# A change to a kernel

A Trainium2 kernel in raw Bass. Each change is traced through the code before it is run; then its result is given, and at the end why.

## The inputs

The reference program's inputs, by name, type and shape:

~~~text
x: float32 [4, 32, 128, 128]
L0_conv_filters: float32 [24, 2, 15, 15]
L0_conv_w1: float32 [32, 768]
L0_conv_b1: float32 [32]
L1_conv_weight: float32 [32, 32, 5, 5]
L2_conv_w1: float32 [32, 128]
L2_conv_b1: float32 [128]
L2_conv_w2: float32 [128, 288]
L2_conv_b2: float32 [288]
L3_conv_weights1: float32 [32, 32, 16, 16]
~~~

## The kernel

This version passes the check below. Parts that the changes do not touch are left out, as marked.

~~~python
import itertools
import math
from contextlib import ExitStack
import numpy as np
import concourse.bass as bass
from concourse import mybir
from concourse.alu_op_type import AluOpType as ALU
F32 = mybir.dt.float32
F16 = mybir.dt.float16
ACT = mybir.ActivationFunctionType
AX = mybir.AxisListType
ABSMAX = bass.bass_isa.ReduceOp.absmax
B, C, H, W = 4, 32, 128, 128
P = 128
HR, WR = H // 2, W // 2
NPIX = HR * WR
SO = 24
KF = 15
TINY = 1e-30
# ... lines 20 to 31 left out
CQ = C // 2
# ... lines 33 to 43 left out
CHUNK = 512
NCH = NPIX // CHUNK
K1 = 9
K2 = 4
TAPS = 9
TILES = 8
PR1, PC1 = HR + 3, WR + 4
FIRST_ROWS = 19
MODES = 16
TILES0 = 3
MARKS = 6
ORDER = (2, 0, 1)
AHEAD = 2 * MARKS
X_RE, X_IM, Y_RE, C_HALF, C_ALL, Y_IM = range(1, MARKS + 1)
PRODUCTS = ((0, 0), (0, 1), (1, 0))
# ... lines 59 to 62 left out
UNITS = 4
COPIES = 4
SEAM = 5
# ... lines 66 to 74 stand in the diff
            return stack.enter_context(nc.sbuf_tensor(name, shape, dt))
        def sem(name):
            return es.enter_context(nc.semaphore(name))
        X = sb("X", [P, B * NPIX])
# ... lines 79 to 91 left out
        rstd = sb("rstd", [P, B])
        shift = sb("shift", [P, B])
# ... lines 94 to 98 left out
        wmax = sb("wmax", [P, 2])
        w1max = sb("w1max", [P, CQ, UNITS])
        frec32 = sb("frec32", [P, 2, C])
# ... lines 102 to 110 stand in the diff
        sqr = sb("sqr", [P, TILES0, CHUNK], F32, s0)
        sqi = sb("sqi", [P, TILES0, CHUNK], F32, s0)
        mag = sb("mag", [P, TILES0, CHUNK], F32, s0)
        mhl = sb("mhl", [P, 2, 2, TILES0, CHUNK], F16, s0)
        patch = sb("patch", [P, 2, 3, TWIDE], F16, s0)
# ... lines 116 to 121 left out
        PH = sb("PH", [P, 2, 2, PR1, PC1], F16, s1)
# ... lines 123 to 131 left out
        W2 = sb("W2", [P, K2 * 4, C], F32, s2)
        W2h = sb("W2h", [P, B, K2, P], F16, s2)
        W2l = sb("W2l", [P, B, K2, P], F16, s2)
# ... lines 135 to 168 stand in the diff
        pw = es.enter_context(nc.psum_tensor("pw", [P, CHUNK], F32))
        w1s = wload[:, 0:CQ * UNITS * C].rearrange("p (q n) -> p q n", q=CQ)
        py16 = py[:, :, :].bitcast(F16)
        fws = sqr[:, :, :].rearrange("p t n -> p (t n)")[:, 0:2 * FSLOTS * C].rearrange("p (a g m) -> p a g m", a=2, m=C)
        re_bank = [pc[:, 0, :], pc[:, 1, :]]
        odd_bank = [pc[:, 2, :], pc[:, 3, :]]
        c_bank = [pn[:, :], pw[:, :]]
        n0 = CQ * UNITS * C
# ... lines 177 to 195 left out
        def cc(name):
            at, n = CONST_AT[name]
            return cst[:, at:at + n]
# ... lines 199 to 255 left out
        norm_ready = sem("norm_ready")
# ... lines 257 to 261 left out
        tile_out = sem("tile_out")
# ... lines 263 to 265 left out
        pool_ready = sem("pool_ready")
        hid_sum = sem("hid_sum")
# ... lines 268 to 288 stand in the diff
        v_chain = sem("v_chain")
        p_chain = sem("p_chain")
        INJOB = 4
        LASTJOB = INJOB + 2 * B
# ... lines 293 to 311 left out
        TILES_BEFORE = [TILES * k for k in range(2 * B + 1)]
        def reflect(engine, rows, link, top=True, bottom=True):
# ... lines 314 to 327 left out
        def _(sp):
# ... lines 329 to 450 left out
            for b in range(2, B):
                sp.wait_ge(x1_part, NCH * (b - 1))
                sp.dma_start(xin[b % 2], xn[:, b * NPIX:(b + 1) * NPIX]).then_inc(xn_in[b % 2], 16)
# ... lines 454 to 479 stand in the diff
        @block.gpsimd
        def _(gp):
            steps = [0]
            def link(ins):
                steps[0] += 1
                ins.then_inc(p_chain, 1)
                gp.wait_ge(p_chain, steps[0])
# ... lines 487 to 494 left out
            gp.wait_ge(fmax_ready, 1)
            nc.gpsimd.partition_all_reduce(fall[:, :], fmax[:, :], P, ABSMAX).then_inc(fall_ready, 1)
            gp.wait_ge(wmax_ready, 1)
            nc.gpsimd.partition_all_reduce(wall[:, 0:1], wmax[:, 0:1], P, ABSMAX).then_inc(wall_ready, 1)
            def rows(n, parts, i):
# ... lines 500 to 577 left out
            for b in range(2):
                gp.wait_ge(xn_in[b], 16 * NCH)
                for n in range(NCH):
                    gp.wait_ge(w1x_ready, (NG - 2) * CQ + b * NCH + n + 1)
                    xc = X[:, b * NPIX + n * CHUNK:b * NPIX + (n + 1) * CHUNK]
# ... lines 583 to 586 left out
            def low_part(k):
                layer, b = JOBS[k]
                s = k % 2
                if k > 0:
                    gp.wait_ge(hi_done, 2 * (k + 1))
                    nc.gpsimd.tensor_tensor(PH[:, s, 1, 1:1 + HR, 1:1 + WR],
                                            t32[:, :].rearrange("p (r w) -> p r w", w=WR),
                                            PH[:, s, 0, 1:1 + HR, 1:1 + WR], ALU.subtract).then_inc(lo_done, 1)
                rows = PH[:, s, :, :, :]
                if k == 0 or k >= B + 2:
                    return
                if layer == 2:
                    link(nc.gpsimd.memset(rows[:, :, 0:1, :], 0.0))
                    link(nc.gpsimd.memset(rows[:, :, 1 + HR:PR1, :], 0.0))
                    link(nc.gpsimd.memset(rows[:, :, :, 0:1], 0.0))
                    nc.gpsimd.memset(rows[:, :, :, 1 + WR:PC1], 0.0).then_inc(bordered, 1)
                    return
                gp.wait_ge(lo_done, k + 1)
                reflect(nc.gpsimd, rows, link).then_inc(bordered, 1)
# ... lines 606 to 612 stand in the diff
                act.wait_ge(var_ready, j + 1)
                nc.scalar.activation(std[:, 0:n], var[:, 0:n], ACT.Sqrt).then_inc(std_ready, 1)
            root(0, 1)
            act.wait_ge(norm_ready, 1)
            act.wait_ge(zeros_set, 2)
            raw = X[:, 0:BLOCK[0][1] * W].rearrange("p (r w t) -> p r w t", t=2, w=WR)
            nc.scalar.activation(area(0, 0, 0, WR), raw[:, :, :, 0], ACT.Identity, bias=shift[:, 0:1],
                                 scale=rstd[:, 0:1]).then_inc(first_hi, 1)
            act.wait_ge(first_diff, 1)
            nc.scalar.activation(area(1, 0, 0, DWID), diff, ACT.Identity, scale=rstd[:, 0:1]).then_inc(first_hi, 1)
            nc.scalar.activation(area(2, 0, 0, WR), diff1, ACT.Identity, scale=rstd[:, 0:1]).then_inc(first_hi, 1)
            act.wait_ge(wrec_ready, 1)
            for i, (to, w) in enumerate(zip(by_kind(w1hl[:, :, 0, :]), by_kind(w1s))):
                nc.scalar.activation(to, w, ACT.Identity, scale=w1col[:, i:i + 1]).then_inc(w1_hi, 1)
# ... lines 627 to 677 left out
            def high_part(k):
# ... lines 679 to 688 left out
                parts = ((0, FIRST_ROWS - 1, hi_first), (FIRST_ROWS - 1, HR, hi_done)) if k == 0 else ((0, HR, hi_done), )
                for r0, r1, signal in parts:
                    nc.scalar.activation(PH[:, k % 2, 0, 1 + r0:1 + r1, 1:1 + WR],
                                         xb[:, r0 * WR:r1 * WR].rearrange("p (r w) -> p r w", w=WR),
                                         ACT.Identity, bias=sh, scale=r).then_inc(signal, 1)
                if k:
                    nc.scalar.activation(t32[:, :], xb, ACT.Identity, bias=sh, scale=r).then_inc(hi_done, 1)
            high_part(0)
            root(INJOB, 1)
            act.wait_ge(norm_ready, INJOB + 1)
            for b in range(2, B):
                xb = X[:, b * NPIX:(b + 1) * NPIX]
                nc.scalar.activation(xb, xb, ACT.Identity, bias=shift[:, b:b + 1],
                                     scale=rstd[:, b:b + 1]).then_inc(in_done, 1)
            for k in range(1, 2 * B):
                high_part(k)
# ... lines 705 to 714 stand in the diff
            def link(ins):
                steps[0] += 1
                ins.then_inc(v_chain, 1)
                ve.wait_ge(v_chain, steps[0])
            def batch_stats(b, loaded=None):
                for i in range(NCH):
                    if loaded is not None and i % (NCH // 4) == 0:
                        ve.wait_ge(loaded[i // (NCH // 4)], 16)
# ... lines 723 to 733 left out
            def finish_norm(j, n, done=None, first=0):
                r, sh = rstd[:, first:first + n], shift[:, first:first + n]
                if 1 <= j <= 3:
                    ve.wait_ge(sums_in[j - 1], 32 if j == 3 else 16)
                    m = 4 if j == 2 else 8
                    to = red[:, 0:n, :].rearrange("p n s -> p (n s)")
                    link(nc.vector.tensor_reduce(to, gath[:, 0:2 * n * m].rearrange("p (m s) -> p s m", m=m),
                                                 AX.X, ALU.add))
                    link(nc.vector.tensor_scalar(to, to, 1.0 / m, None, ALU.mult))
                else:
                    ve.wait_ge(group_sums, j + 1)
                    link(nc.vector.tensor_copy(red[:, 0:n, :].rearrange("p n s -> p (n s)"), pn[:, 0:2 * n]))
                link(nc.vector.tensor_tensor(var[:, 0:n], red[:, 0:n, 0], red[:, 0:n, 0], ALU.mult))
                link(nc.vector.tensor_tensor(var[:, 0:n], red[:, 0:n, 1], var[:, 0:n], ALU.subtract))
                nc.vector.tensor_scalar(var[:, 0:n], var[:, 0:n], 0.0, EPS, ALU.max, ALU.add).then_inc(var_ready, 1)
                ve.wait_ge(std_ready, j + 1)
                link(nc.vector.reciprocal(r, std[:, 0:n]))
                ins = nc.vector.scalar_tensor_tensor(sh, red[:, 0:n, 0], -1.0, r, ALU.mult, ALU.mult)
                if done is None:
                    link(ins)
                else:
                    ins.then_inc(done, 1)
# ... lines 756 to 974 left out
                nc.vector.tensor_scalar(hid[:, :], pw[:, 8:9], cc("vb1"), 0.0, ALU.add, ALU.max).then_inc(hid_ready, 1)
            def filters(b):
                ve.wait_ge(k_sum, b + 1)
                link(nc.vector.tensor_tensor(k9[:, :], pw[:, 16:16 + TAPS], cc("vb2"), ALU.add))
# ... lines 979 to 991 left out
                flat = W2[:, :, :].rearrange("p n c -> p (n c)")
                fh = W2h[:, b, :, :].rearrange("p s m -> p (s m)")
                link(nc.vector.tensor_copy(fh, flat))
                nc.vector.tensor_tensor(W2l[:, b, :, :].rearrange("p s m -> p (s m)"), flat, fh,
                                        ALU.subtract).then_inc(filters_ready, 1)
            def evict(k, i0, i1):
                layer, b = JOBS[k]
                scale = lscale[:, 0:1] if layer == 1 else kscale[:, b:b + 1]
                for i in range(i0, i1):
                    ve.wait_ge(tile_done, TILES_BEFORE[k] + i + 1)
# ... lines 1002 to 1007 left out
                    for n, (acc, ps, to) in enumerate(todo):
                        ins = nc.vector.scalar_tensor_tensor(xb[to, :], acc[ps, :], scale[to, :], xb[to, :],
                                                             ALU.mult, ALU.add)
                        if n == len(todo) // 2 - 1:
                            link(ins)
# ... lines 1013 to 1018 stand in the diff
                layer, b = JOBS[k]
                at = b * NPIX + i * CHUNK
                ve.wait_ge(tile_out, FREE + TILES_BEFORE[k] + i + 1)
                ins = nc.vector.bn_stats(out_stats(b)[:, i, :] if layer == 1 else bst[:, i, :], X[:, at:at + CHUNK])
                if layer == 1:
                    ins.then_inc(x2_stat, 1)
                return ins
            for k in range(2 * B):
# ... lines 1027 to 1052 left out
                    filters(FILTER_IMAGE[k])
                last = tile_stats(k, NCH - 1)
                if JOBS[k][0] == 2:
# ... lines 1056 to 1154 stand in the diff
            nc.tensor.sem_inc(tile_out, FREE)
            nc.tensor.sem_inc(square_done, 2)
# ... lines 1157 to 1163 stand in the diff
                                       mom[:, 0:n, :].rearrange("p n s -> p (n s)"), start=True, stop=True)
                if pooled:
                    ins = nc.tensor.matmul(pn[:, 2:4], cc("channel"), mom[:, 0:1, :].rearrange("p n s -> p (n s)"),
                                           start=True, stop=True)
                ins.then_inc(group_sums, 1)
# ... lines 1169 to 1172 left out
                last = nc.tensor.matmul(pw[:, i:i + 1], frows[0:1, i, :], cc("one")[0:1, :], start=True, stop=True)
# ... lines 1174 to 1176 left out
            def zeros(to, start, stop):
                return nc.tensor.matmul(to, zero16[:, :], zero16[:, :].unsqueeze(1).broadcast_to([P, 4, P]),
                                        start=start, stop=stop)
# ... lines 1180 to 1344 left out
            for k in range(2 * B):
# ... lines 1346 to 1358 left out
                tiles(k, 5, 1)
                tiles(k, 6, 2)
# ... lines 1361 to 1419 stand in the diff
        at += n
    return where, at
CONST_AT, CONST_COLS = _const_columns()
def _shape_constants():
    p = np.arange(P)
    chan, ph = p % C, p // C
    parts = {}
# ... lines 1427 to 1438 left out
    for q in range(4):
        for s in range(K2):
            for a in range(2):
                for e in range(2):
                    dy = 2 * (s // 2) + q // 2 - (2 - a) + 1
                    dx = 2 * (s % 2) + q % 2 - (2 - e) + 1
# ... lines 1445 to 1467 stand in the diff
def _row_pairs(v):
    v = v.reshape(B, C, 2, YH, 2, W).transpose(1, 2, 4, 0, 3, 5)
    return np.ascontiguousarray(v).reshape(P, B * NPIX)
def _filters(f):
    out = np.zeros((P, 2, FSLOTS, 2, C), f.dtype)
# ... lines 1473 to 1478 left out
        for kt in range(2):
# ... lines 1480 to 1495 left out
    one = w.reshape(C, C, SO).transpose(1, 2, 0)
# ... lines 1497 to 1521 left out
def kernel(x, L0_conv_filters, L0_conv_w1, L0_conv_b1, L1_conv_weight, L2_conv_w1, L2_conv_b1, L2_conv_w2,
# ... lines 1523 to 1526 left out
    parts = _shape_constants()
    parts["b1"] = np.tile(np.asarray(L0_conv_b1), 4)[:, None]
    parts["vb1"] = np.asarray(L2_conv_b1)[:, None]
    parts["vb2"] = np.tile(np.asarray(L2_conv_b2).reshape(C, TAPS), (4, 1))
# ... lines 1531 to 1537 stand in the diff
        "xn": _phases(x),
        "fw": _filters(np.asarray(L0_conv_filters)),
        "w1": _mix(np.asarray(L0_conv_w1)),
        "lw": _blocks(np.asarray(L1_conv_weight)),
        "v1": np.ascontiguousarray(L2_conv_w1),
        "v2": np.ascontiguousarray(np.tile(np.asarray(L2_conv_w2).reshape(P, C, TAPS).transpose(0, 2, 1),
                                           (1, 1, 4))).reshape(P, TAPS * P),
# ... lines 1545 to 1559 stand in the diff
~~~

## The check

Each version is built for the chip and then run in the instruction-level simulator with its race detector on. The run must end, and the outputs must be finite and agree with the reference within bounds. A version can fail by a data race, a semaphore race, a deadlock, NaN or inf, wrong values, a read of memory that it has not written, or a refusal by the build. The simulator fills memory that was never written with NaN and refuses most reads of bytes that still belong to an earlier tile.

## Change 1, to the kernel above

~~~diff
--- before.py
+++ after.py
@@ -66,9 +66,12 @@
 CHUNKS = ((0, 4), (4, 8), (8, 16), (16, 24), (24, 32))
 FREE = 10
 TT = NPIX // P
-IBAS = 4
-INVERSE = [(b, n) for n0, n1 in ((0, IBAS), (IBAS, NCH)) for b in range(B) for n in range(n0, n1)]
-def build(nc, xt, xn, fw, w1, lw, v1, v2, w3, w3n, const, basis, ibasis, out):
+WIDE = 3 * 4 * CHUNK
+GROUPS = NCH
+ACT_TILES = (0, 1, 3)
+BLOCKS = 4
+INVERSE = [(2 * p + b, 2 * g + c) for p in range(2) for g in range(BLOCKS) for c in range(2) for b in range(2)]
+def build(nc, xt, xn, fw, w1, lw, v1, v2, w3, w3n, const, trig, rows_f, rows_i, out):
     es = ExitStack()
     with es:
         def sb(name, shape, dt=F32, stack=es):
@@ -102,9 +105,13 @@
         w1col = sb("w1col", [P, 2])
         wall = sb("wall", [P, 2])
         wrec = sb("wrec", [P, 2])
-        wload = sb("wload", [P, (IBAS - 1) * 4 * CHUNK])
+        wload = sb("wload", [P, WIDE])
         HL = sb("HL", [P, TILES0 * AREA * ROW + 16], F16)
         mv3 = sb("mv3", [P, B, 2])
+        w3max = sb("w3max", [P, 5])
+        w3all = sb("w3all", [P, 1])
+        w3rec = sb("w3rec", [P, 1])
+        oscale = sb("oscale", [P, 1])
         zero16 = sb("zero16", [P, P], F16)
         s0 = ExitStack()
         HL1 = sb("HL1", [P, TILES0 * AREA1 * ROW + 16], F16, s0)
@@ -135,34 +142,32 @@
         s2.close()
         s1.close()
         s3 = ExitStack()
+        rowi = sb("rowi", [P, BLOCKS, 2, 8, 2, P], F16, s3)
         G = sb("G", [P, 2, B * C], F32, s3)
         XX = sb("XX", [P, 2, B, 2, C], F32, s3)
-        WW = sb("WW", [P, 2, C, 2, C], F32, s3)
         R = sb("R", [P, 2, B, C], F32, s3)
-        LL = sb("LL", [P, 2, 2, 4, C], F32, s3)
-        LLhl = sb("LLhl", [P, B, 2, 4, 4 * C], F16, s3)
-        w3max = sb("w3max", [P, 1], F32, s3)
-        w3all = sb("w3all", [P, 1], F32, s3)
-        w3rec = sb("w3rec", [P, 1], F32, s3)
-        oscale = sb("oscale", [P, 1], F32, s3)
-        ident16 = sb("ident16", [P, P], F16, s3)
+        RH = sb("RH", [P, 2, 2, B * C], F16, s3)
         s4 = ExitStack()
-        WL = sb("WL", [P, 2, 2, C * C], F32, s4)
-        xg = sb("xg", [P, 2, B, P], F32, s4)
-        xhl = sb("xhl", [P, 2, 2, B * P], F16, s4)
+        xg = sb("xg", [P, B, CHUNK], F32, s4)
+        xhl = sb("xhl", [P, 2, 2, B, CHUNK], F16, s4)
         xT = sb("xT", [P, 2, 2 * B * P], F16, s4)
+        Z = sb("Z", [P, 2, 2, CHUNK], F16, s4)
         s4.close()
-        prod = sb("prod", [P, 2, C, 2 * C], F32, s3)
+        prod = sb("prod", [P, 2, 2, C, 2 * C], F32, s3)
+        V = sb("V", [P, BLOCKS, 2, CHUNK], F16, s3)
         s3.close()
         def by_kind(v):
             n = v.shape[2] // UNITS
             return [v[:, :, u0 * n:u1 * n] for u0, u1 in ((0, 2), (2, 4))]
         hl_flat = HL[:, :].bitcast(F32)
         xin = [hl_flat[:, 0:NPIX], wload[:, 0:NPIX]]
-        ibas = [v.bitcast(F16).rearrange("p (h m n) -> p h m n", h=2, m=4)
-                for v in [hl_flat[:, 0:4 * CHUNK]]
-                + [wload[:, i * 4 * CHUNK:(i + 1) * 4 * CHUNK] for i in range(IBAS - 1)]]
-        bas = hl_flat[:, 4 * CHUNK:8 * CHUNK].bitcast(F16).rearrange("p (s h n) -> p s h n", s=4, h=2)
+        WL = wload[:, 0:4 * C * C].rearrange("p (k t n) -> p k t n", k=2, t=2)
+        rowf = wload[:, 4 * C * C:WIDE].bitcast(F16).rearrange("p (s t h m) -> p s t h m", s=2, t=4, h=2)
+        WW = hl_flat[:, 0:4 * C * C].rearrange("p (k o t i) -> p k o t i", k=2, o=C, t=2)
+        trig_at = HL[:, 8 * C * C:8 * C * C + 256 + 4 * 256 + P]
+        colf = trig_at[:, 0:256].rearrange("p (r e h n) -> p r e h n", r=2, e=2, h=2)
+        coli = trig_at[:, 256:1280].rearrange("p (e h n) -> p e h n", e=2, h=2)
+        ident16 = trig_at[:, 1280:1280 + P]
         pc = es.enter_context(nc.psum_tensor("pc", [P, 4, CHUNK], F32))
         py = es.enter_context(nc.psum_tensor("py", [P, 2, CHUNK], F32))
         pn = es.enter_context(nc.psum_tensor("pn", [P, CHUNK], F32))
@@ -268,21 +273,30 @@
         hid_ready = sem("hid_ready")
         k_sum = sem("k_sum")
         w3_in = sem("w3_in")
-        bas_in = [sem(f"bas_in{i}") for i in range(4)]
-        ibas_in = [sem(f"ibas_in{i}") for i in range(IBAS)]
+        trig_in = sem("trig_in")
+        rowf_in = [sem(f"rowf_in{i}") for i in range(2)]
+        rowi_in = [sem(f"rowi_in{i}") for i in range(BLOCKS)]
         w3max_ready = sem("w3max_ready")
         w3all_ready = sem("w3all_ready")
-        ident_ready = sem("ident_ready")
-        xg_norm = sem("xg_norm")
+        ww_ready = sem("ww_ready")
         xg_hi = sem("xg_hi")
         xg_ready = sem("xg_ready")
         xT_done = sem("xT_done")
-        xT_out = sem("xT_out")
-        spec_tile = sem("spec_tile")
-        spec_done = sem("spec_done")
+        xT_act = sem("xT_act")
+        xT_dve = sem("xT_dve")
+        col_tile = sem("col_tile")
+        z_hi = sem("z_hi")
+        z_lo = sem("z_lo")
+        row_group = sem("row_group")
         G_ready = sem("G_ready")
         Gn_ready = sem("Gn_ready")
-        LL_ready = sem("LL_ready")
+        XX_ready = sem("XX_ready")
+        prod_ready = sem("prod_ready")
+        reduced = sem("reduced")
+        R_ready = sem("R_ready")
+        v_done = sem("v_done")
+        v_hi = sem("v_hi")
+        v_lo = sem("v_lo")
         inv_done = sem("inv_done")
         inv_out = sem("inv_out")
         saved = sem("saved")
@@ -454,26 +468,23 @@
             sp.wait_ge(y_out, NG + 1)
             sp.dma_start(v1s[:, :], v1).then_inc(v_in, 16)
             sp.dma_start(v2s[:, :, :].rearrange("p t m -> p (t m)"), v2).then_inc(v_in, 16)
+            def row_table(q):
+                sp.dma_start(rowf[:, q % 2, :, :, :].rearrange("p t h m -> p (t h m)"), rows_f[q]).then_inc(rowf_in[q % 2], 16)
             sp.wait_ge(x1_done, 2)
-            for s in range(4):
-                sp.dma_start(bas[:, s, :, :].rearrange("p h n -> p (h n)"), basis[s]).then_inc(bas_in[s], 16)
-            for s in range(IBAS):
-                sp.dma_start(ibas[s].rearrange("p h m n -> p (h m n)"), ibasis[s]).then_inc(ibas_in[s], 16)
-            sp.wait_ge(tile_out, FREE + TILES_BEFORE[2 * B])
             for kt in range(2):
                 sp.dma_start(WL[:, kt, 0, :], w3[kt]).then_inc(w3_in, 16)
                 sp.dma_start(WL[:, kt, 1, :], w3n[kt]).then_inc(w3_in, 16)
-            with sp.Fori(1, TT // 4) as t4:
-                for s in range(4):
-                    sp.wait_ge(spec_tile, 4 * t4 + (s - 3))
-                    sp.dma_start(bas[:, s, :, :].rearrange("p h n -> p (h n)"),
-                                 basis[bass.ds(4 * t4 + s, 1)].rearrange("o p n -> (o p) n")
-                                 ).then_inc(bas_in[s], 16)
+            sp.dma_start(trig_at, trig).then_inc(trig_in, 16)
+            row_table(0)
+            row_table(1)
+            sp.wait_ge(tile_out, FREE + TILES_BEFORE[2 * B])
+            for g in range(BLOCKS):
+                sp.dma_start(rowi[:, g, :, :, :, :].rearrange("p k n h m -> p (k n h m)"), rows_i[g]).then_inc(rowi_in[g], 16)
+            for q in range(2, GROUPS):
+                sp.wait_ge(row_group, q - 1)
+                row_table(q)
             for i, (b, n) in enumerate(INVERSE):
                 sp.wait_ge(inv_out, i + 1)
-                if b == B - 1 and n + IBAS < NCH:
-                    sp.dma_start(ibas[n].rearrange("p h m n -> p (h m n)"), ibasis[n + IBAS]
-                                 ).then_inc(ibas_in[n], 16)
                 cols = slice(b * NPIX + n * CHUNK, b * NPIX + (n + 1) * CHUNK)
                 sp.dma_start(out[:, cols], X[:, cols]).then_inc(saved, 16)
             sp.wait_ge(saved, 16 * len(INVERSE))
@@ -606,7 +617,22 @@
             for k in range(2 * B):
                 low_part(k)
             gp.wait_ge(w3max_ready, 1)
-            nc.gpsimd.partition_all_reduce(w3all[:, :], w3max[:, :], P, ABSMAX).then_inc(w3all_ready, 1)
+            nc.gpsimd.partition_all_reduce(w3all[:, :], w3max[:, 4:5], P, ABSMAX).then_inc(w3all_ready, 1)
+            for kt in range(2):
+                a = WL[:, kt, 0, :].rearrange("p (o i) -> p o i", i=C)
+                n = WL[:, kt, 1, :].rearrange("p (o i) -> p o i", i=C)
+                nc.gpsimd.tensor_tensor(WW[:, kt, :, 0, :], a, n, ALU.add).then_inc(ww_ready, 1)
+                nc.gpsimd.tensor_tensor(WW[:, kt, :, 1, :], a, n, ALU.subtract).then_inc(ww_ready, 1)
+            gp.wait_ge(ww_ready, 4)
+            gp.wait_ge(XX_ready, 4)
+            for b in range(1, B):
+                if b >= 2:
+                    gp.wait_ge(reduced, 2 * (b - 1))
+                for kt in range(2):
+                    nc.gpsimd.tensor_tensor(
+                        prod[:, b % 2, kt, :, :], WW[:, kt, :, :, :].rearrange("p o t i -> p o (t i)"),
+                        XX[:, kt, b, :, :].rearrange("p t i -> p (t i)").unsqueeze(1).broadcast_to([P, C, 2 * C]),
+                        ALU.mult).then_inc(prod_ready, 1)
         @block.scalar
         def _(act):
             def root(j, n):
@@ -705,10 +731,39 @@
                 if 2 <= k < B + 2:
                     root(job(k + 2), 1)
             root(LASTJOB, B)
-            with act.Fori(0, TT // 2) as t2:
-                for s in range(2):
-                    act.wait_ge(xT_done, 2 * t2 + (s + 1 + 2))
-                    nc.scalar.activation(xT[:, s, :], py16[:, s, :], ACT.Identity).then_inc(xT_out, 1)
+            act.wait_ge(norm_ready, LASTJOB + 1)
+            def high_chunk(q, b):
+                if b == 0 and q >= 2:
+                    act.wait_ge(xT_done, 4 * (q - 1))
+                nc.scalar.activation(xhl[:, q % 2, 0, b, :], X[:, b * NPIX + q * CHUNK:b * NPIX + (q + 1) * CHUNK],
+                                     ACT.Identity, bias=shift[:, b:b + 1], scale=rstd[:, b:b + 1]).then_inc(xg_hi, 1)
+            def columns_high(q):
+                act.wait_ge(col_tile, 4 * (q + 1))
+                if q >= 2:
+                    act.wait_ge(row_group, q - 1)
+                nc.scalar.activation(Z[:, q % 2, 0, :], pc[:, q % 4, :], ACT.Identity).then_inc(z_hi, 1)
+            for b in range(B):
+                high_chunk(0, b)
+            for q in range(GROUPS):
+                for n, tt in enumerate(ACT_TILES):
+                    t = 4 * q + tt
+                    act.wait_ge(xT_done, t + 1)
+                    if t >= 2:
+                        act.wait_ge(col_tile, t - 1)
+                    nc.scalar.activation(xT[:, t % 2, :], py16[:, t % 2, :], ACT.Identity).then_inc(xT_act, 1)
+                    if n == 0 and q >= 1:
+                        columns_high(q - 1)
+                    if q + 1 < GROUPS:
+                        high_chunk(q + 1, n)
+                if q + 1 < GROUPS:
+                    high_chunk(q + 1, B - 1)
+            columns_high(GROUPS - 1)
+            for p in range(2):
+                for g in range(BLOCKS):
+                    act.wait_ge(v_done, 4 * p + g + 1)
+                    if p == 1:
+                        act.wait_ge(inv_done, 4 * (g + 1))
+                    nc.scalar.activation(V[:, g, 0, :], py[:, g % 2, :], ACT.Identity).then_inc(v_hi, 1)
         @block.vector
         def _(ve):
             steps = [0]
@@ -1013,6 +1068,15 @@
                     ins.then_inc(tile_out, 1)
                     if i > 0:
                         tile_stats(k, i - 1)
+                    if k == 2 * B - 2 and i % 2 == 1:
+                        weight_max(i // 2)
+            def weight_max(i):
+                if i == 0:
+                    ve.wait_ge(w3_in, 64)
+                link(nc.vector.tensor_reduce(w3max[:, i:i + 1], WL[:, i // 2, i % 2, :], AX.X, ALU.max,
+                                             apply_absolute_value=True))
+                if i == 3:
+                    nc.vector.tensor_reduce(w3max[:, 4:5], w3max[:, 0:4], AX.X, ALU.max).then_inc(w3max_ready, 1)
             def out_stats(b):
                 return bstx[:, b * NCH:(b + 1) * NCH, :] if b < B - 1 else bst[:, NCH:2 * NCH, :]
             def tile_stats(k, i):
@@ -1056,99 +1120,95 @@
                     link(last)
                     link(nc.vector.bn_aggr(mv3[:, JOBS[k][1], :], bst[:, 0:NCH, :].rearrange("p n s -> p (n s)")))
             moments_of(mv3, B)
-            finish_norm(LASTJOB, B)
-            nc.vector.tensor_copy(ident16[:, :], cc("ident")).then_inc(ident_ready, 1)
-            for part, (t0, t1) in enumerate([(0, 4), (4, 8), (8, 11), (11, TT // 2)]):
-                with ve.Fori(t0, t1) as t2:
-                    for s in range(2):
-                        ve.wait_ge(xT_done, 2 * t2 + (s + 1))
-                        for b in range(B):
-                            last = nc.vector.tensor_scalar(
-                                xg[:, s, b, :], X[:, bass.ds(t2 * (2 * P) + (b * NPIX + s * P), P)],
-                                rstd[:, b:b + 1], shift[:, b:b + 1], ALU.mult, ALU.add)
-                        last.then_inc(xg_norm, 1)
-                        ve.wait_ge(xg_norm, 2 * t2 + (s + 1))
-                        tile = xg[:, s, :, :].rearrange("p b n -> p (b n)")
-                        nc.vector.tensor_copy(xhl[:, s, 0, :], tile).then_inc(xg_hi, 1)
-                        ve.wait_ge(xg_hi, 2 * t2 + (s + 1))
-                        nc.vector.tensor_tensor(xhl[:, s, 1, :], tile, xhl[:, s, 0, :],
-                                                ALU.subtract).then_inc(xg_ready, 1)
-                if part == 0:
-                    ve.wait_ge(w3_in, 64)
-                    nc.vector.tensor_reduce(w3max[:, :], WL[:, :, :, :].rearrange("p k t n -> p (k t n)"), AX.X,
-                                            ALU.max, apply_absolute_value=True).then_inc(w3max_ready, 1)
-                elif part == 1:
-                    ve.wait_ge(w3all_ready, 1)
-                    link(nc.vector.tensor_scalar(w3all[:, :], w3all[:, :], TINY, None, ALU.max))
-                    nc.vector.tensor_scalar(oscale[:, :], w3all[:, :], 1.0 / H, None, ALU.mult)
-                    link(nc.vector.reciprocal(w3rec[:, :], w3all[:, :]))
-                    link(nc.vector.tensor_scalar(w3rec[:, :], w3rec[:, :], 0.5, None, ALU.mult))
-                if part >= 2:
-                    kt = part - 2
-                    a = WL[:, kt, 0, :].rearrange("p (o i) -> p o i", i=C)
-                    n = WL[:, kt, 1, :].rearrange("p (o i) -> p o i", i=C)
-                    nc.vector.tensor_tensor(WW[:, kt, :, 0, :], a, n, ALU.add)
-                    link(nc.vector.tensor_tensor(WW[:, kt, :, 1, :], a, n, ALU.subtract))
-            ve.wait_ge(spec_done, 1)
-            cosw = cc("cosw").rearrange("p (k g) -> p k g", k=2)
-            sinw = cc("sinw").rearrange("p (k g) -> p k g", k=2)
-            for sgn in range(2):
-                tab = sinw if sgn else cosw
-                for g in range(4):
-                    for kt in range(2):
-                        gk = G[:, kt, :].rearrange("p (b c) -> p b c", b=B)
-                        acc = pc[:, 2 * sgn + kt, :].rearrange("p (b g c) -> p b g c", b=B, g=4)
-                        if sgn == 0 and g == 0:
-                            ins = nc.vector.tensor_scalar(gk, acc[:, :, g, :], tab[:, kt, g:g + 1], None, ALU.mult)
-                        else:
-                            ins = nc.vector.scalar_tensor_tensor(gk, acc[:, :, g, :], tab[:, kt, g:g + 1], gk,
-                                                                 ALU.mult, ALU.add)
-                        if sgn == 1 and g == 3:
-                            ins.then_inc(G_ready, 1)
-                    if not (sgn == 1 and g == 3):
-                        link(ins)
+            finish_norm(LASTJOB, B, norm_ready)
+            ve.wait_ge(norm_ready, LASTJOB + 1)
+            def low_chunks(q, b0):
+                for b in range(b0, b0 + 2):
+                    last = nc.vector.tensor_scalar(
+                        xg[:, b, :], X[:, b * NPIX + q * CHUNK:b * NPIX + (q + 1) * CHUNK],
+                        rstd[:, b:b + 1], shift[:, b:b + 1], ALU.mult, ALU.add)
+                link(last)
+                for b in range(b0, b0 + 2):
+                    ve.wait_ge(xg_hi, 4 * q + b + 1)
+                    nc.vector.tensor_tensor(xhl[:, q % 2, 1, b, :], xg[:, b, :], xhl[:, q % 2, 0, b, :],
+                                            ALU.subtract).then_inc(xg_ready, 1)
+            def columns_low(q):
+                ve.wait_ge(z_hi, q + 1)
+                nc.vector.tensor_tensor(Z[:, q % 2, 1, :], pc[:, q % 4, :], Z[:, q % 2, 0, :],
+                                        ALU.subtract).then_inc(z_lo, 1)
+            low_chunks(0, 0)
+            low_chunks(0, 2)
+            for q in range(GROUPS):
+                if q + 1 < GROUPS:
+                    low_chunks(q + 1, 0)
+                if q >= 1:
+                    columns_low(q - 1)
+                t = 4 * q + 2
+                ve.wait_ge(xT_done, t + 1)
+                ve.wait_ge(col_tile, t - 1)
+                nc.vector.tensor_copy(xT[:, t % 2, :], py16[:, t % 2, :]).then_inc(xT_dve, 1)
+                if q + 1 < GROUPS:
+                    low_chunks(q + 1, 2)
+            columns_low(GROUPS - 1)
+            ve.wait_ge(w3all_ready, 1)
+            link(nc.vector.tensor_scalar(w3all[:, :], w3all[:, :], TINY, None, ALU.max))
+            nc.vector.tensor_scalar(oscale[:, :], w3all[:, :], 1.0 / H, None, ALU.mult)
+            link(nc.vector.reciprocal(w3rec[:, :], w3all[:, :]))
+            link(nc.vector.tensor_scalar(w3rec[:, :], w3rec[:, :], 0.5, None, ALU.mult))
+            ve.wait_ge(row_group, GROUPS)
+            for kt, acc in enumerate((pn, pw)):
+                nc.vector.tensor_scalar(G[:, kt, :], acc[:, 0:P], 1.0 / H, None, ALU.mult).then_inc(G_ready, 1)
             ve.wait_ge(G_ready, 2)
             ve.wait_ge(Gn_ready, 1)
+            xx = pn[:, 0:P].rearrange("p (k n) -> p k n", k=2)
             for kt in range(2):
                 nc.vector.tensor_scalar(XX[:, kt, :, 0, :], G[:, kt, :].rearrange("p (b c) -> p b c", b=B),
-                                        w3rec[:, 0:1], None, ALU.mult)
-                last = nc.vector.tensor_scalar(XX[:, kt, :, 1, :],
-                                               pn[:, kt * P:(kt + 1) * P].rearrange("p (b c) -> p b c", b=B),
-                                               w3rec[:, 0:1], None, ALU.mult)
+                                        w3rec[:, 0:1], None, ALU.mult).then_inc(XX_ready, 1)
+                nc.vector.tensor_scalar(XX[:, kt, :, 1, :],
+                                        py[:, 0, kt * P:(kt + 1) * P].rearrange("p (b c) -> p b c", b=B),
+                                        w3rec[:, 0:1], None, ALU.mult).then_inc(XX_ready, 1)
+            ve.wait_ge(XX_ready, 4)
+            link(nc.vector.tensor_copy(xx, XX[:, :, 0, :, :].rearrange("p k t i -> p k (t i)")))
+            ve.wait_ge(ww_ready, 4)
+            def reduce_modes(b, kt):
+                if b >= 1:
+                    ve.wait_ge(prod_ready, 2 * (b - 1) + kt + 1)
+                nc.vector.tensor_reduce(R[:, kt, b, :], prod[:, b % 2, kt, :, :], AX.X, ALU.add).then_inc(reduced, 1)
+                if kt == 0:
+                    return
+                ve.wait_ge(reduced, 2 * (b + 1))
+                link(nc.vector.tensor_copy(RH[:, :, 0, b * C:(b + 1) * C], R[:, :, b, :]))
+                nc.vector.tensor_tensor(RH[:, :, 1, b * C:(b + 1) * C], R[:, :, b, :], RH[:, :, 0, b * C:(b + 1) * C],
+                                        ALU.subtract).then_inc(R_ready, 1)
+            def rows_low(p, g):
+                ve.wait_ge(v_hi, 4 * p + g + 1)
+                nc.vector.tensor_tensor(V[:, g, 1, :], py[:, g % 2, :], V[:, g, 0, :], ALU.subtract).then_inc(v_lo, 1)
+            def add(i0):
+                for i in range(i0, i0 + 4):
+                    b, n = INVERSE[i]
+                    ve.wait_ge(inv_done, i + 1)
+                    xc = X[:, b * NPIX + n * CHUNK:b * NPIX + (n + 1) * CHUNK]
+                    nc.vector.scalar_tensor_tensor(xc, pc[:, i % 4, :], oscale[:, 0:1], xc,
+                                                   ALU.mult, ALU.add).then_inc(inv_out, 1)
+            for kt in range(2):
+                last = nc.vector.tensor_tensor(
+                    prod[:, 0, kt, :, :], WW[:, kt, :, :, :].rearrange("p o t i -> p o (t i)"),
+                    xx[:, kt, :].unsqueeze(1).broadcast_to([P, C, 2 * C]),
+                    ALU.mult)
             link(last)
-            def mix_modes(b):
+            for b in range(2):
                 for kt in range(2):
-                    last = nc.vector.tensor_tensor(
-                        prod[:, kt, :, :], WW[:, kt, :, :, :].rearrange("p o t i -> p o (t i)"),
-                        XX[:, kt, b, :, :].rearrange("p t i -> p (t i)").unsqueeze(1).broadcast_to([P, C, 2 * C]),
-                        ALU.mult)
-                link(last)
-                link(nc.vector.tensor_reduce(R[:, :, b, :], prod[:, :, :, :], AX.X, ALU.add))
-                for sgn in range(2):
-                    tab = cc("sin" if sgn else "cos").rearrange("p (k g) -> p k g", k=2)
-                    for kt in range(2):
-                        last = nc.vector.tensor_tensor(
-                            LL[:, sgn, kt, :, :], R[:, kt, b, :].unsqueeze(1).broadcast_to([P, 4, C]),
-                            tab[:, kt, :].unsqueeze(2).broadcast_to([P, 4, C]), ALU.mult)
-                link(last)
-                flat = LL[:, :, :, :, :].rearrange("p s k g o -> p (s k g o)")
-                parts = LLhl[:, b, :, :, :].rearrange("p h m n -> p h (m n)")
-                link(nc.vector.tensor_copy(parts[:, 0, :], flat))
-                ins = nc.vector.tensor_tensor(parts[:, 1, :], flat, parts[:, 0, :], ALU.subtract)
-                ins.then_inc(LL_ready, 1)
-            def add(i):
-                b, n = INVERSE[i]
-                ve.wait_ge(inv_done, i + 1)
-                xc = X[:, b * NPIX + n * CHUNK:b * NPIX + (n + 1) * CHUNK]
-                nc.vector.scalar_tensor_tensor(xc, pc[:, i % 4, :], oscale[:, 0:1], xc,
-                                               ALU.mult, ALU.add).then_inc(inv_out, 1)
-            mix_modes(0)
-            for b in range(1, B):
-                mix_modes(b)
-                for i in range((b - 1) * IBAS, b * IBAS):
-                    add(i)
-            for i in range((B - 1) * IBAS, len(INVERSE)):
-                add(i)
+                    reduce_modes(b, kt)
+            for p in range(2):
+                rows_low(p, 0)
+                rows_low(p, 1)
+                for g in range(BLOCKS):
+                    add(16 * p + 4 * g)
+                    if g + 2 < BLOCKS:
+                        rows_low(p, g + 2)
+                    if p == 0 and g < 3:
+                        for b, kt in (((2, 0), (2, 1)), ((3, 0), ), ((3, 1), ))[g]:
+                            reduce_modes(b, kt)
         @block.tensor
         def _(pe):
             nc.tensor.sem_inc(conv_done, AHEAD)
@@ -1157,7 +1217,6 @@
             nc.tensor.sem_inc(c_read, 1)
             nc.tensor.sem_inc(y_zero, CQ // 2)
             nc.tensor.sem_inc(y_out, 1)
-            nc.tensor.sem_inc(xT_done, 2)
             def stats(j, n, pooled=False):
                 pe.wait_ge(moments, j + 1)
                 ins = nc.tensor.matmul(pn[:, 0:2 * n], cc("rows" if j == 0 else "channel" if j == INJOB else "group"),
@@ -1361,59 +1420,97 @@
                 if FILTER_IMAGE[k] is not None:
                     taps_sum(FILTER_IMAGE[k])
             stats(LASTJOB, B)
-            pe.wait_ge(tile_out, FREE + TILES_BEFORE[2 * B])
-            for m in range(4):
-                zeros(pc[:, m, :], True, False)
-            def transposes(t, s):
-                pe.wait_ge(xg_ready, t + 1)
+            pe.wait_ge(trig_in, 16)
+            def transposes(t):
+                pe.wait_ge(xg_ready, 4 * (t // 4 + 1))
+                if t >= 2:
+                    column_data(t - 2)
+                pixels = slice(t % 4 * P, (t % 4 + 1) * P)
                 for i in range(2 * B):
-                    last = nc.tensor.transpose(py16[:, s % 2, i * P:(i + 1) * P],
-                                               xhl[:, s % 2, i // B, i % B * P:(i % B + 1) * P], ident16[:, :])
+                    last = nc.tensor.transpose(py16[:, t % 2, i * P:(i + 1) * P],
+                                               xhl[:, t // 4 % 2, i // B, i % B, pixels], ident16)
                 last.then_inc(xT_done, 1)
-            def spectrum(t, s, t4):
-                pe.wait_ge(xT_out, t + 1)
-                pe.wait_ge(bas_in[s], t4 * 16 + 16)
-                for m in range(4):
-                    for wt, h in ((0, 0), (0, 1), (1, 0)):
-                        last = nc.tensor.matmul(pc[:, m, :], bas[:, s, wt, m * P:(m + 1) * P],
-                                                xT[:, s % 2, h * B * P:(h + 1) * B * P], start=False, stop=False)
-                last.then_inc(spec_tile, 1)
-            pe.wait_ge(ident_ready, 1)
-            transposes(0, 0)
-            with pe.Fori(0, TT // 4 - 1) as t4:
-                for s in range(4):
-                    transposes(t4 * 4 + (s + 1), (s + 1) % 4)
-                    spectrum(t4 * 4 + s, s, t4)
-            t4 = TT // 4 - 1
-            for s in range(4):
-                if s < 3:
-                    transposes(t4 * 4 + s + 1, s + 1)
-                spectrum(t4 * 4 + s, s, t4)
-            for m in range(4):
-                last = zeros(pc[:, m, :], False, True)
-            last.then_inc(spec_done, 1)
+            def column_data(t):
+                q, tt = t // 4, t % 4
+                if tt in ACT_TILES:
+                    pe.wait_ge(xT_act, 3 * q + ACT_TILES.index(tt) + 1)
+                else:
+                    pe.wait_ge(xT_dve, q + 1)
+            def column_transform(t):
+                q = t // 4
+                column_data(t)
+                if t % 4 == 0 and q >= 4:
+                    pe.wait_ge(z_lo, q - 3)
+                data = xT[:, t % 2, :].rearrange("p (h b g c) -> p h b g c", h=2, b=B, g=4)
+                for e in range(2):
+                    for wt, h in PRODUCTS:
+                        for j in range(4):
+                            last = nc.tensor.matmul(pc[32 * j:32 * j + 32, q % 4, t % 4 * P:(t % 4 + 1) * P],
+                                                    colf[:, j // 2, e, wt, :], data[:, h, :, 2 * (j % 2) + e, :],
+                                                    start=e == wt == h == 0, stop=e == wt == 1)
+                last.then_inc(col_tile, 1)
+            def row_transform(q):
+                pe.wait_ge(z_lo, q + 1)
+                pe.wait_ge(rowf_in[q % 2], 16 * (q // 2 + 1))
+                for tt in range(4):
+                    for kt, acc in enumerate((pn, pw)):
+                        for wt, h in PRODUCTS:
+                            last = nc.tensor.matmul(acc[:, 0:P], rowf[:, q % 2, tt, wt, kt * P:(kt + 1) * P],
+                                                    Z[:, q % 2, h, tt * P:(tt + 1) * P],
+                                                    start=q == tt == wt == h == 0,
+                                                    stop=q == GROUPS - 1 and tt == 3 and wt == 1)
+                last.then_inc(row_group, 1)
+            transposes(0)
+            for t in range(TT):
+                if t + 1 < TT:
+                    transposes(t + 1)
+                column_transform(t)
+                if t % 4 == 3 and t > 3:
+                    row_transform(t // 4 - 1)
+            row_transform(GROUPS - 1)
             pe.wait_ge(G_ready, 2)
             perm = cc("mirror").rearrange("p (i o m) -> p i o m", i=2, o=2)
             for o in range(2):
                 for i in range(2):
-                    last = nc.tensor.matmul(pn[:, o * P:(o + 1) * P], perm[:, i, o, :], G[:, i, :],
+                    last = nc.tensor.matmul(py[:, 0, o * P:(o + 1) * P], perm[:, i, o, :], G[:, i, :],
                                             start=(i == 0), stop=(i == 1))
             last.then_inc(Gn_ready, 1)
-            for i, (b, n) in enumerate(INVERSE):
-                pe.wait_ge(LL_ready, b + 1)
-                pe.wait_ge(ibas_in[n % IBAS], 16 * (n // IBAS + 1))
-                if i >= 4:
-                    pe.wait_ge(inv_out, i - 3)
-                mm = 0
-                for m in range(4):
-                    for wt, h in ((0, 0), (0, 1), (1, 0)):
-                        last = nc.tensor.matmul(pc[:, i % 4, :], LLhl[:, b, wt, m, :], ibas[n % IBAS][:, h, m, :],
-                                                start=(mm == 0), stop=(mm == 11))
-                        mm += 1
-                last.then_inc(inv_done, 1)
+            def rows_inverse(p, g):
+                pe.wait_ge(R_ready, 2 * p + 2)
+                pe.wait_ge(rowi_in[g], 16)
+                if 4 * p + g >= 2:
+                    pe.wait_ge(v_lo, 4 * p + g - 1)
+                for n in range(8):
+                    for kt in range(2):
+                        for wt, h in PRODUCTS:
+                            last = nc.tensor.matmul(py[:, g % 2, n * 2 * C:(n + 1) * 2 * C], rowi[:, g, kt, n, wt, :],
+                                                    RH[:, kt, h, p * 2 * C:(p + 1) * 2 * C],
+                                                    start=kt == wt == h == 0, stop=kt == wt == 1)
+                last.then_inc(v_done, 1)
+            def columns_inverse(p, g):
+                pe.wait_ge(v_lo, 4 * p + g + 1)
+                rows = V[:, g, :, :].rearrange("p h (r a b o) -> p h r a b o", r=4, a=2, b=2)
+                for i in range(16 * p + 4 * g, 16 * p + 4 * g + 4):
+                    b, n = INVERSE[i]
+                    if i >= 4:
+                        pe.wait_ge(inv_out, i - 3)
+                    for half in range(2):
+                        for wt, h in PRODUCTS:
+                            for ae in range(4):
+                                last = nc.tensor.matmul(pc[32 * ae:32 * ae + 32, i % 4, half * 256:(half + 1) * 256],
+                                                        rows[:, wt, 2 * (n % 2) + half, ae // 2, b % 2, :],
+                                                        coli[:, ae % 2, h, :], start=wt == h == 0, stop=wt == 1)
+                    last.then_inc(inv_done, 1)
+            for p in range(2):
+                rows_inverse(p, 0)
+                rows_inverse(p, 1)
+                for g in range(BLOCKS):
+                    columns_inverse(p, g)
+                    if g + 2 < BLOCKS:
+                        rows_inverse(p, g + 2)
 def _const_columns():
     widths = [("rows", P), ("group", P), ("channel", P), ("ident", P), ("mirror", 4 * P), ("taps", TAPS * 4 * K2), ("chan", C),
-              ("cosw", 8), ("sinw", 8), ("cos", 8), ("sin", 8), ("one", 1), ("b1", 1), ("vb1", 1), ("vb2", TAPS)]
+              ("one", 1), ("b1", 1), ("vb1", 1), ("vb2", TAPS)]
     at, where = 0, {}
     for name, n in widths:
         where[name] = (at, n)
@@ -1445,23 +1542,36 @@
                     if 0 <= dy < 3 and 0 <= dx < 3:
                         taps[ph == q, 3 * dy + dx, s, a, e] = 1.0
     parts["taps"] = taps.reshape(P, -1)
-    k1, k2 = (m // MODES).reshape(2, P), (m % MODES).reshape(2, P)
-    for name, f in (("cos", np.cos), ("sin", np.sin)):
-        table = [[f(2 * math.pi * (k1[kt] * (g // 2) + k2[kt] * (g % 2)) / H) for g in range(4)] for kt in range(2)]
-        parts[name] = np.array(table).transpose(2, 0, 1).reshape(P, 8)
-        parts[name + "w"] = parts[name] / H
     return parts
-def _bases():
+def _halves(v):
+    high = v.astype(np.float16)
+    return np.stack([high, (v - high).astype(np.float16)])
+def _trig():
+    k2, w = np.arange(MODES), np.arange(WR)
+    angle = [2 * math.pi * k2[:, None] * (2 * w[None, :] + e) / H for e in range(2)]
+    cas = np.stack([np.stack([np.cos(a) + np.sin(a), np.cos(a) - np.sin(a)]) for a in angle]).reshape(2, 2 * MODES, WR)
+    colf = np.zeros((2, WR, 2, 2, 2 * MODES))
+    coli = np.zeros((4, 2 * MODES, 2, 4, WR))
+    for r in range(2):
+        colf[r, :, r] = cas.transpose(2, 0, 1)
+    for r in range(4):
+        coli[r, :, :, r] = cas.transpose(1, 0, 2)
+    colf = _halves(colf.reshape(P, 2, 2, 2 * MODES)).transpose(1, 2, 3, 0, 4).reshape(P, -1)
+    coli = _halves(coli.reshape(P, 2, 4 * WR)).transpose(1, 2, 0, 3).reshape(P, -1)
+    return np.ascontiguousarray(np.concatenate([colf, coli, np.eye(P, dtype=np.float16)], 1))
+def _row_tables():
     m = np.arange(MODES * MODES)
-    pos = np.arange(NPIX)
-    turns = (m[:, None] // MODES * (pos[None, :] // WR) + m[:, None] % MODES * (pos[None, :] % WR)) % HR
-    angle = 2 * math.pi * turns / HR
-    cas = np.stack([np.cos(angle) + np.sin(angle), np.cos(angle) - np.sin(angle)]).reshape(4, P, NPIX)
-    high = cas.astype(np.float16)
-    parts = np.stack([high, (cas - high).astype(np.float16)])
-    basis = parts.reshape(2, 4 * P, TT, P).transpose(2, 3, 0, 1).reshape(TT, P, 2 * 4 * P)
-    ibasis = parts.reshape(2, 4, P, NCH, CHUNK).transpose(3, 2, 0, 1, 4).reshape(NCH, P, 2 * 4 * CHUNK)
-    return np.ascontiguousarray(basis), np.ascontiguousarray(ibasis)
+    k1, k2 = m // MODES, m % MODES
+    def table(y):
+        angle = 2 * math.pi * k1[None, :] * y[:, None] / H
+        same = (np.arange(MODES)[:, None] == k2[None, :]) * 1.0
+        wave = np.stack([np.cos(angle), np.sin(angle)], 1)
+        return (wave[:, :, None, :] * same[None, None, :, :]).reshape(P, MODES * MODES)
+    forward = _halves(np.stack([table(4 * t + np.arange(4)) for t in range(TT)]))
+    rows_f = forward.reshape(2, GROUPS, 4, P, 2 * P).transpose(1, 3, 2, 0, 4).reshape(GROUPS, P, -1)
+    inverse = _halves(np.stack([table(8 * (n // 2) + 2 * np.arange(4) + n % 2) for n in range(8 * BLOCKS)]))
+    rows_i = inverse.reshape(2, BLOCKS, 8, P, 2, P).transpose(1, 5, 4, 2, 0, 3).reshape(BLOCKS, P, -1)
+    return np.ascontiguousarray(rows_f), np.ascontiguousarray(rows_i)
 def _phases(v):
     v = v.reshape(B, C, HR, 2, WR, 2).transpose(3, 5, 1, 0, 2, 4)
     return np.ascontiguousarray(v).reshape(P, B * NPIX)
@@ -1531,7 +1641,7 @@
     const = np.zeros((P, CONST_COLS), np.float32)
     for name, (at, n) in CONST_AT.items():
         const[:, at:at + n] = parts[name]
-    basis, ibasis = _bases()
+    rows_f, rows_i = _row_tables()
     w3, w3n = _modes(np.asarray(L3_conv_weights1))
     arrays = {
         "xt": _row_pairs(x.transpose(0, 1, 3, 2)),
@@ -1545,15 +1655,16 @@
         "w3": w3,
         "w3n": w3n,
         "const": const,
-        "basis": basis,
-        "ibasis": ibasis,
+        "trig": _trig(),
+        "rows_f": rows_f,
+        "rows_i": rows_i,
     }
     nc = bacc.Bacc("TRN2", target_bir_lowering=False, num_devices=1)
     t = {n: nc.dram_tensor(n, a.shape, F16 if a.dtype == np.float16 else F32, kind="ExternalInput").ap()
          for n, a in arrays.items()}
     out = nc.dram_tensor("out", (P, B * NPIX), F32, kind="ExternalOutput").ap()
     build(nc, t["xt"], t["xn"], t["fw"], t["w1"], t["lw"], t["v1"], t["v2"], t["w3"], t["w3n"],
-          t["const"], t["basis"], t["ibasis"], out)
+          t["const"], t["trig"], t["rows_f"], t["rows_i"], out)
     r = run_bass_kernel_spmd(nc, [arrays], core_ids=[0])
     got = r.results[0]["out"].reshape(2, 2, C, B, HR, WR).transpose(3, 2, 4, 0, 5, 1)
     return np.ascontiguousarray(got).reshape(B, C, H, W)
~~~

### Trace

1. The diff in order:
 - Constants: `WIDE`=6144, `GROUPS`=8, `BLOCKS`=4, and a new `INVERSE` order.
 - SBUF: `wload` is the same size. `w3max` and its relatives move to the outer scope. s3 has `rowi`, `G`, `XX`, `R`, `RH`; s4 has `xg`, `xhl`, `xT`, `Z`, then `prod` and `V` follow. `WL`/`rowf` are views of `wload`, and `WW`/`trig_at` are views of `HL`.
 - New semaphores from `trig_in` to `v_lo`.
 - SP: table loads and output stores.
 - Pool: `WW`, and `prod` for b=1..3.
 - ACT: high halves, `xT` copies, `Z`, `V`.
 - DVE: weight maximum, low halves, one `xT` copy in four, mode mixing, adds.
 - PE: separable transforms through `pc`, `py`, `pn`, `pw`.
 - Host: `_trig`, `_row_tables`.

2. View sizes. `WL` takes 4·1024=4096 fp32. `rowf` takes 2048 fp32 = 4096 fp16 = 2·4·2·256. `trig_at` is 256+1024+128=1408 fp16 from 8192 to 9600. The old `ibas`, `bas` and `xin` views of `HL` ended at 8192, and AREA and ROW are left out, so the fit of 9600 cannot be confirmed. The old `ibas` covered all of `wload` after the same `x1_done` wait of 2. The HL tail is written after that wait and after `sp.wait_ge(y_out, NG + 1)`.

3. Space. s3 holds 32+1+2+1+1 = 37 KiB. s4 holds 8+16+4+4 = 32 KiB; `prod` 32 plus `V` 8 gives 40 KiB. The new peak is 77 KiB against 30+28=58 before. The peaks of s0 to s2 are left out (`PH` alone is about 36 KiB), so no total can be formed.

4. Does `prod` overwrite live data? It covers exactly `xg`, `xhl`, `xT`, `Z`. Its writers wait `XX_ready` 4, which comes after `ve.wait_ge(row_group, GROUPS)`, so PE has finished with `xT` and `Z`. `rowi` loads only after all `tile_out` increments, when the convolution buffers are consumed.

5. Norm count. `finish_norm(LASTJOB, B, norm_ready)` adds one and both readers wait 13. `INJOB + 1`=5 at job 4 shows one increment per job so far. Jobs 5 to 11 are in omitted lines.

6. Weights. `weight_max(i // 2)` at k=6 runs for i=1,3,5,7, giving 0..3; the first waits `w3_in` 64, four DMAs of 16. The last reduces columns 0:4 into column 4 and signals. Pool then reads `w3max[:, 4:5]` and fills `WW` in `hl_flat` 0:4096. The chain goes through `x1_done`, so `xin[0]` is finished.

7. Forward startup. ACT makes chunk 0 (`xg_hi` 1..4), DVE gives `xg_ready` 4, PE does tiles 0 and 1. ACT copies tile 0 and makes chunk (1,0); it copies tile 1 and makes (1,1). DVE's `low_chunks(1, 0)` needs `xg_hi` 5 and 6, then it copies tile 2 on `xT_done` 3 and `col_tile` 1. ACT copies tile 3 on `col_tile` 2, then makes (1,2) and (1,3). `transposes(4)` needs `xg_ready` 8, which `low_chunks(1, 2)` supplies. Is `columns_high(0)` circular? It needs `col_tile` 4, from column 3, issued after `transposes(4)`, which needs nothing from `columns_high(0)`. No cycle.

8. Middle trip q=4. Column tile 16 writes `pc` bank 0 after `z_lo` 1, the low part of q=0, itself after `z_hi` 1. `columns_high(3)` waits `row_group` 2, so row transform 1 has freed Z slot 1. That transform was issued after column 11, before tile 16. The last group ends with `columns_high(7)`, `columns_low(7)` and `row_transform(7)`.

9. Slot reuse. `transposes(t)` waits `column_data(t-2)`, freeing `py16[:, t%2]`. `xT` writers wait `col_tile` t-1. `xhl` chunk q waits `xT_done` 4(q-1); the low writer follows `xg_hi`. For `xg`, is a same-engine rewrite open? Each `low_chunks` has a `link` between old reads and new writes of a given pair. `rowf` slot q%2 is reloaded after `row_group` q-1, and PE waits 16(q//2+1): for q=6, 64, the fourth load.

10. Written bits. In `column_transform`, each quadrant j gets a start on its first product of each tile. The Trainium skill's PSUM page says a start clears bits over the bank on the written quadrants, not data; earlier tiles in the bank are complete, and groups j sit in different quadrants. `e == wt == 1` stops at the last product. `pn` and `pw` start once at q=0 and nothing else writes them until q=7. The row inverse finishes each n before the next starts; the column inverse interleaves only quadrants.

11. Bank conflicts. Mirror matmuls write `py` bank 0 after `G_ready` 2; tiles 30 and 31 were copied out before. `XX` reads `py`, and PE rewrites it only after `R_ready` 2. `xx` in `pn` is 128 fp32 columns, written after `G_ready` 2, as fp32. The product takes one PSUM and one SBUF input, which is legal; Pool reads `XX` in SBUF only.

12. Mixing. `reduced` counts 2 after b=0, so Pool's b=2 may reuse slot 0; b=3 waits 4. DVE for (b,kt) waits `prod_ready` 2(b-1)+kt+1. `R_ready` 2 releases p=0, 4 releases p=1.

13. Inverse. PE issues rows 0, 1, columns 0, rows 2, columns 1, rows 3, columns 2, 3. Rows g=2 wait `v_lo` 1. DVE does low 0, 1, adds 0-3, low 2, reductions, adds 4-7, low 3. Column i=4 waits `inv_out` 1, available. For p=1 ACT waits `inv_done` 4(g+1), when column block (0,g) has read `V[:, g]`. Rows (1,0) wait `R_ready` 4, produced before DVE's adds 12-15. Final counts: `inv_done` 32, `saved` 512. No circular wait.

14. Values. Column output partition 32j holds row 4t+j (r=j//2, row phase j%2), matching `table(4 * t + np.arange(4))`. The host gives rows `(j, cos/sin, k2)`, and cos·cas + sin·(cos−sin) is the wanted sum. `rows_i` transposes to (block, mode, kt, n, h, row), the order of the `rowi` load. For inverse n=2g+c, r=2c+half equals `2 * (n % 2) + half`; partitions 32·ae match `_phases`. Scales 1/H, 0.5/w3all and w3all/H are kept. Three fp16 high/low products drop only low·low.

15. Forecast: no fault is found in the printed lines. The riskiest access is the trig table in HL beyond 8192, covered by `sp.wait_ge(y_out, NG + 1)` and `sp.wait_ge(x1_done, 2)`, with its extent and the SBUF peak left unprinted. The riskiest reuse, `V` at p=1, is closed by `act.wait_ge(inv_done, 4 * (g + 1))`. A pass is expected; a space refusal or a race on the HL tail is the remainder.

Verdict before the run: it passes the check (chance of passing: 77 in 100).

### Result

The version passed the check. It also gave the right result on a Trainium2 chip.

## Why change 1 passed

A near version failed with a data race:

~~~text
PsumBankConflict: PSUM bank conflict (core 0): DVE READ(pn) and the earlier Activation READ(pn) both use PSUM bank 6, partitions 0-31, and nothing orders them: the earlier instruction is Activation instruction #2933 and engine DVE is only synchronized with Activation instructions through #2932.
Prior Instruction I-4144 : ACT Activation wait:S[XX_ready]>=4 out=[dt.float32@XX_set:[[512, 128], [1, 512]]] in=[dt.float32@pn_set:[[512, 128], [1, 512]], 0, 1, 0] func=ActivationFunctionType.Identity  update:S[XX_copied]++1
[cut]
~~~

From that version to this one (the hunks that bear on the fault; one other is left out):

~~~diff
--- before.py
+++ after.py
@@ -626,5 +625,5 @@
                 nc.gpsimd.tensor_tensor(WW[:, kt, :, 1, :], a, n, ALU.subtract).then_inc(ww_ready, 1)
             gp.wait_ge(ww_ready, 4)
-            gp.wait_ge(XX_copied, 1)
+            gp.wait_ge(XX_ready, 4)
             for b in range(1, B):
                 if b >= 2:
@@ -760,7 +759,4 @@
                     high_chunk(q + 1, B - 1)
             columns_high(GROUPS - 1)
-            act.wait_ge(XX_ready, 4)
-            nc.scalar.activation(XX[:, :, :, :, :].rearrange("p k b t c -> p (k b t c)"), pn[:, :],
-                                 ACT.Identity).then_inc(XX_copied, 1)
             for p in range(2):
                 for g in range(BLOCKS):
@@ -1165,12 +1161,13 @@
             ve.wait_ge(G_ready, 2)
             ve.wait_ge(Gn_ready, 1)
-            xx = pn[:, :].rearrange("p (k b t c) -> p k b t c", k=2, b=B, t=2)
+            xx = pn[:, 0:P].rearrange("p (k n) -> p k n", k=2)
             for kt in range(2):
-                nc.vector.tensor_scalar(xx[:, kt, :, 0, :], G[:, kt, :].rearrange("p (b c) -> p b c", b=B),
+                nc.vector.tensor_scalar(XX[:, kt, :, 0, :], G[:, kt, :].rearrange("p (b c) -> p b c", b=B),
                                         w3rec[:, 0:1], None, ALU.mult).then_inc(XX_ready, 1)
-                nc.vector.tensor_scalar(xx[:, kt, :, 1, :],
+                nc.vector.tensor_scalar(XX[:, kt, :, 1, :],
                                         py[:, 0, kt * P:(kt + 1) * P].rearrange("p (b c) -> p b c", b=B),
                                         w3rec[:, 0:1], None, ALU.mult).then_inc(XX_ready, 1)
             ve.wait_ge(XX_ready, 4)
+            link(nc.vector.tensor_copy(xx, XX[:, :, 0, :, :].rearrange("p k t i -> p k (t i)")))
             ve.wait_ge(ww_ready, 4)
             def reduce_modes(b, kt):
@@ -1197,5 +1194,5 @@
                 last = nc.vector.tensor_tensor(
                     prod[:, 0, kt, :, :], WW[:, kt, :, :, :].rearrange("p o t i -> p o (t i)"),
-                    xx[:, kt, 0, :, :].rearrange("p t i -> p (t i)").unsqueeze(1).broadcast_to([P, C, 2 * C]),
+                    xx[:, kt, :].unsqueeze(1).broadcast_to([P, C, 2 * C]),
                     ALU.mult)
             link(last)
~~~

The place most easily broken is `pn` (bank 6, per the message) during mode mixing. In the near version DVE wrote XX's values into `pn`. After `XX_ready` 4, ACT copied all 512 columns to SBUF, while DVE went on to read `pn` as an operand of its own b=0 products. DVE waited only on `XX_ready` and `ww_ready`; `XX_copied` gated Pool alone. The message names the ACT read and says DVE was synchronized only through the ACT instruction before it. The DVE partner is cut off and is likely that `tensor_tensor`.

Here the `activation` on `pn` is gone. DVE writes `XX` directly in SBUF, Pool waits `gp.wait_ge(XX_ready, 4)`, and only DVE touches `pn`: `link(nc.vector.tensor_copy(xx, XX[:, :, 0, :, :].rearrange("p k t i -> p k (t i)")))` fills 128 columns and orders the write before the products. PE's earlier accumulation in `pn` ended before `ve.wait_ge(row_group, GROUPS)`, and its mirror matmuls write `py`. The deciding rule is in the Trainium skill's PSUM page and in the message: two engines on one bank and quadrant must be ordered, even read against read. The near version on a chip was not run.

The trace in hindsight. The forecast was right. Step 11 came closest to the deciding place: it orders PE's `py` accesses and notes that Pool reads only SBUF, but it never says that ACT no longer touches `pn`, nor that two reads can conflict, and step 15 names other accesses as riskiest. Recounted and true: `trig_at` ends at 9600, the new late peak is 77 KiB, the q=6 table wait is 64, the last norm wait is 13, `saved` ends at 512. Steps 2, 3 and 5 rested on left-out lines (extent of `HL`, earlier space peaks, jobs 5 to 11). The pass settles that `HL` holds the table, that the space fits and that the norm count is met.

To carry over. When a change lets one engine copy a PSUM bank out while another engine uses that bank as an operand, check for a wait between the two engines even if both only read; the semaphore that releases a third engine does not order them.
